# A change to a kernel

A Trainium2 kernel in Tile for eight cores. Each change is traced through the code before it is run; then its result is given, and at the end why.

## The reference

~~~python
import numpy as np
import jax
import jax.numpy as jnp
def _softmax(x, axis=-1):
    return jax.nn.softmax(x, axis=axis)
def _gelu(x):
    return jax.nn.gelu(x, approximate=True)
def _silu(x):
    return jax.nn.silu(x)
def _sigmoid(x):
    return jax.nn.sigmoid(x)
def _layernorm(x, axis=-1, eps=1e-05):
    m = jnp.mean(x, axis=axis, keepdims=True)
    v = jnp.var(x, axis=axis, keepdims=True)
    return (x - m) / jnp.sqrt(v + eps)
def _scatter_add(tgt, idx, src, axis=0):
    return tgt.at[idx].add(src)
def _segment_sum(src, seg, n):
    return jax.ops.segment_sum(src, seg, n)
kernel_name = 'mk_seq_preln_d1_jaxref_r8_8e1583'
def setup_float32(seed: int=0):
    np.random.seed(seed)
    _w = jnp.asarray
    def _L0_attn_setup():
        import jax, jax.numpy as jnp
        import numpy as np
        import math
        D_MODEL = 128
        N_HEADS = 16
        HEAD_DIM = D_MODEL // N_HEADS
        def rotary_embedding(dim, seq_len):
            inv_freq = 1.0 / 10000.0 ** (jnp.arange(0, dim, 2, dtype=jnp.float32) / dim)
            t = jnp.arange(seq_len, dtype=jnp.float32)
            freqs = t[:, None] * inv_freq[None, :]
            return jnp.concatenate((freqs, freqs), axis=-1)
        def apply_rope(x, rope):
            x1 = x[..., ::2]
            x2 = x[..., 1::2]
            ang = rope[..., ::2]
            c, s = (jnp.cos(ang), jnp.sin(ang))
            o1 = x1 * c - x2 * s
            o2 = x1 * s + x2 * c
            return jnp.stack((o1, o2), axis=-1).reshape(x.shape)
        key = jax.random.key(0)
        ks = jax.random.split(key, 9)
        d = D_MODEL
        sc = 1.0 / math.sqrt(d)
        return {'x': jax.random.normal(ks[0], (2, 256, d), dtype=jnp.float32), 'Wq': jax.random.normal(ks[1], (d, d), dtype=jnp.float32) * sc, 'bq': jax.random.normal(ks[2], (d,), dtype=jnp.float32) * 0.02, 'Wk': jax.random.normal(ks[3], (d, d), dtype=jnp.float32) * sc, 'bk': jax.random.normal(ks[4], (d,), dtype=jnp.float32) * 0.02, 'Wv': jax.random.normal(ks[5], (d, d), dtype=jnp.float32) * sc, 'bv': jax.random.normal(ks[6], (d,), dtype=jnp.float32) * 0.02, 'Wo': jax.random.normal(ks[7], (d, d), dtype=jnp.float32) * sc, 'bo': jax.random.normal(ks[8], (d,), dtype=jnp.float32) * 0.02}
    _L0_attn_in = _L0_attn_setup()
    def _L0_ffn_setup():
        import jax, jax.numpy as jnp
        import numpy as np
        D_MODEL, FF_DIM = (128, 256)
        N_SHARED, N_ROUTED, TOP_K = (1, 8, 2)
        BATCH, SEQ = (2, 256)
        key = jax.random.key(0)
        ks = jax.random.split(key, 8)
        init = lambda k, shape: jax.random.normal(k, shape, jnp.float32) * 0.02
        x = jax.random.normal(ks[0], (BATCH, SEQ, D_MODEL), jnp.float32)
        Wg = init(ks[1], (D_MODEL, N_ROUTED))
        Ws1 = init(ks[2], (D_MODEL, FF_DIM))
        Ws3 = init(ks[3], (D_MODEL, FF_DIM))
        Ws2 = init(ks[4], (FF_DIM, D_MODEL))
        We1 = init(ks[5], (N_ROUTED, D_MODEL, FF_DIM))
        We3 = init(ks[6], (N_ROUTED, D_MODEL, FF_DIM))
        We2 = init(ks[7], (N_ROUTED, FF_DIM, D_MODEL))
        return {'x': x, 'Wg': Wg, 'Ws1': Ws1, 'Ws3': Ws3, 'Ws2': Ws2, 'We1': We1, 'We3': We3, 'We2': We2}
    _L0_ffn_in = _L0_ffn_setup()
    _d = {'L0_attn_x': _L0_attn_in['x'], 'L0_attn_Wq': _L0_attn_in['Wq'], 'L0_attn_bq': _L0_attn_in['bq'], 'L0_attn_Wk': _L0_attn_in['Wk'], 'L0_attn_bk': _L0_attn_in['bk'], 'L0_attn_Wv': _L0_attn_in['Wv'], 'L0_attn_bv': _L0_attn_in['bv'], 'L0_attn_Wo': _L0_attn_in['Wo'], 'L0_attn_bo': _L0_attn_in['bo'], 'L0_ffn_Wg': _L0_ffn_in['Wg'], 'L0_ffn_Ws1': _L0_ffn_in['Ws1'], 'L0_ffn_Ws3': _L0_ffn_in['Ws3'], 'L0_ffn_Ws2': _L0_ffn_in['Ws2'], 'L0_ffn_We1': _L0_ffn_in['We1'], 'L0_ffn_We3': _L0_ffn_in['We3'], 'L0_ffn_We2': _L0_ffn_in['We2']}
    _x0 = _d['L0_attn_x']
    _d['L0_attn_x'] = jax.random.normal(jax.random.fold_in(jax.random.key(0), 1), (16, 256, 128), dtype=_x0.dtype)
    del _x0
    return _d
def reference_float32(L0_attn_x, L0_attn_Wq, L0_attn_bq, L0_attn_Wk, L0_attn_bk, L0_attn_Wv, L0_attn_bv, L0_attn_Wo, L0_attn_bo, L0_ffn_Wg, L0_ffn_Ws1, L0_ffn_Ws3, L0_ffn_Ws2, L0_ffn_We1, L0_ffn_We3, L0_ffn_We2):
    def _L0_attn_ref(x, Wq, bq, Wk, bk, Wv, bv, Wo, bo):
        import jax, jax.numpy as jnp
        import numpy as np
        import math
        D_MODEL = 128
        N_HEADS = 16
        HEAD_DIM = D_MODEL // N_HEADS
        def rotary_embedding(dim, seq_len):
            inv_freq = 1.0 / 10000.0 ** (jnp.arange(0, dim, 2, dtype=jnp.float32) / dim)
            t = jnp.arange(seq_len, dtype=jnp.float32)
            freqs = t[:, None] * inv_freq[None, :]
            return jnp.concatenate((freqs, freqs), axis=-1)
        def apply_rope(x, rope):
            x1 = x[..., ::2]
            x2 = x[..., 1::2]
            ang = rope[..., ::2]
            c, s = (jnp.cos(ang), jnp.sin(ang))
            o1 = x1 * c - x2 * s
            o2 = x1 * s + x2 * c
            return jnp.stack((o1, o2), axis=-1).reshape(x.shape)
        B, S, d = x.shape
        H, Dh = (N_HEADS, HEAD_DIM)
        q = (x @ Wq + bq).reshape(B, S, H, Dh).transpose(0, 2, 1, 3)
        k = (x @ Wk + bk).reshape(B, S, H, Dh).transpose(0, 2, 1, 3)
        v = (x @ Wv + bv).reshape(B, S, H, Dh).transpose(0, 2, 1, 3)
        rope = rotary_embedding(Dh, S)
        q = apply_rope(q, rope)
        k = apply_rope(k, rope)
        scores = jnp.einsum('bhqd,bhkd->bhqk', q, k) / math.sqrt(Dh)
        attn = jax.nn.softmax(scores, axis=-1)
        out = jnp.einsum('bhqk,bhkd->bhqd', attn, v)
        out = out.transpose(0, 2, 1, 3).reshape(B, S, d)
        return out @ Wo + bo
    def _L0_ffn_ref(x, Wg, Ws1, Ws3, Ws2, We1, We3, We2):
        import jax, jax.numpy as jnp
        import numpy as np
        D_MODEL, FF_DIM = (128, 256)
        N_SHARED, N_ROUTED, TOP_K = (1, 8, 2)
        BATCH, SEQ = (2, 256)
        B, S, d = x.shape
        E = Wg.shape[1]
        xf = x.reshape(-1, d)
        T = xf.shape[0]
        gates = jax.nn.sigmoid(xf @ Wg)
        vals, idx = jax.lax.top_k(gates, TOP_K)
        vals = vals / vals.sum(axis=-1, keepdims=True)
        w = jnp.zeros((T, E), x.dtype).at[jnp.arange(T)[:, None], idx].add(vals)
        shared = jax.nn.silu(xf @ Ws1) * (xf @ Ws3) @ Ws2
        h = jax.nn.silu(jnp.einsum('td,edf->tef', xf, We1)) * jnp.einsum('td,edf->tef', xf, We3)
        routed = jnp.einsum('tef,efd,te->td', h, We2, w)
        out = (shared + routed) / (N_SHARED + TOP_K)
        return out.reshape(B, S, d)
    x = L0_attn_x
    x = x + _L0_attn_ref(_layernorm(x, axis=-1), L0_attn_Wq, L0_attn_bq, L0_attn_Wk, L0_attn_bk, L0_attn_Wv, L0_attn_bv, L0_attn_Wo, L0_attn_bo)
    x = x + _L0_ffn_ref(_layernorm(x, axis=-1), L0_ffn_Wg, L0_ffn_Ws1, L0_ffn_Ws3, L0_ffn_Ws2, L0_ffn_We1, L0_ffn_We3, L0_ffn_We2)
    return x
_drawn_inputs = setup_float32
def setup_float32(seed=0):
    import zlib
    import numpy as np
    out = dict(_drawn_inputs(seed))
    spreads = {}
    factors = {'L0_attn_bq': 8.0,
     'L0_attn_bk': 8.0,
     'L0_attn_bo': 2.721,
     'L0_ffn_Wg': 8.0,
     'L0_ffn_Ws1': 8.0,
     'L0_ffn_Ws3': 8.0,
     'L0_ffn_Ws2': 8.0,
     'L0_ffn_We1': 8.0,
     'L0_ffn_We3': 8.0,
     'L0_ffn_We2': 8.0}
    for name, (base, spread) in spreads.items():
        noise = np.random.default_rng([zlib.crc32(name.encode()), seed]).standard_normal(out[name].shape)
        drawn = base * np.exp(spread * noise) if base else spread * noise
        out[name] = jnp.asarray(drawn.astype(out[name].dtype))
    for name, factor in factors.items():
        out[name] = (out[name] * factor).astype(out[name].dtype)
    return out
def setup_inputs():
    return {k: jnp.asarray(v).astype(jnp.bfloat16) for k, v in setup_float32(0).items()}
def reference(**inputs):
    out = reference_float32(**{k: v.astype(jnp.float32) for k, v in inputs.items()})
    return jax.tree.map(lambda v: v.astype(jnp.bfloat16), out)
~~~

## The kernel

This version passes the check below.

~~~python
import numpy as np
from concourse import mybir
BF = mybir.dt.bfloat16
HF = mybir.dt.float16
F32 = mybir.dt.float32
ACT = mybir.ActivationFunctionType
OP = mybir.AluOpType
ET = mybir.EngineType
H, DH, S, D, FF, E = 16, 8, 256, 128, 256, 8
SCALE = 1.0 / float(np.sqrt(DH))
def input_shard_spec():
    return {"L0_attn_x": (("core_a", "core_b", "hbm"), None, None)}
def _constants():
    p = np.arange(128)
    t = np.arange(2)
    pos = (2 * p[None, :] + t[:, None]).reshape(-1).astype(np.float32)
    inv = (1.0 / 10000.0 ** (np.arange(0, DH, 2, dtype=np.float32) / DH)).astype(np.float32)
    pair = (p % 8) // 2
    freq = np.where(pair % 2 == 0, inv[0], inv[2]).astype(np.float32)
    ang = freq[:, None] * pos[None, :]
    sign = np.where(p % 2 == 0, -1.0, 1.0).astype(np.float32)
    mask = np.zeros((128, 4), np.float32)
    mask[p, (p % 32) // 8] = 1.0
    return np.concatenate([np.eye(128, dtype=np.float32), mask, np.cos(ang), np.sin(ang) * sign[:, None]],
                          axis=1).astype(np.float16)
def kernel(tc, ins, outs):
    nc = tc.nc
    V, A, G, T, SP = nc.vector, nc.scalar, nc.gpsimd, nc.tensor, nc.sync
    x = ins["L0_attn_x"]
    out = outs[0]
    cb_d = nc.inline_tensor(_constants(), name="cb_tab")
    with tc.sbuf_pool(name="const", bufs=1) as cp, tc.sbuf_pool(name="work", bufs=2) as wp, \
            tc.psum_pool(name="pM", bufs=2) as pM, tc.psum_pool(name="pA", bufs=1) as pA, \
            tc.manual_schedule(engines={ET.PE, ET.Activation, ET.DVE, ET.Pool, ET.SP}):
        xs = cp.tile([128, 2, 2, 128], BF, name="xs")
        cb = cp.tile([128, 132], HF, name="cb")
        rope = cp.tile([128, 2, 256], HF, name="rope")
        W = {n: cp.tile([128, 128], BF, name="W" + n) for n in "qkvo"}
        brow = cp.tile([128, 4, 128], BF, name="brow")
        Wg = cp.tile([128, 8], BF, name="Wg")
        W1 = cp.tile([128, 9, 256], BF, name="W1")
        W3 = cp.tile([128, 9, 256], BF, name="W3")
        W2 = cp.tile([128, 9, 2, 128], BF, name="W2")
        def ldx(s):
            SP.dma_start(out=xs[:, s], in_=x[s, :, :].rearrange("(p t) d -> p t d", t=2))
        def ldw(n):
            SP.dma_start(out=W[n][:], in_=ins["L0_attn_W" + n][:, :])
        ldx(0)
        SP.dma_start(out=cb[:], in_=cb_d[:, 0:132])
        ldw("k")
        ldw("q")
        SP.dma_start(out=rope[:].rearrange("p a b -> p (a b)"), in_=cb_d[:, 132:644])
        ldw("v")
        ldx(1)
        ldw("o")
        SP.dma_start(out=Wg[:], in_=ins["L0_ffn_Wg"][:, :])
        SP.dma_start(out=W1[:, 8], in_=ins["L0_ffn_Ws1"][:, :])
        SP.dma_start(out=W3[:, 8], in_=ins["L0_ffn_Ws3"][:, :])
        SP.dma_start(out=W2[:, 8], in_=ins["L0_ffn_Ws2"][:, :].rearrange("(p c) d -> p c d", c=2))
        for h in range(2):
            es = slice(4 * h, 4 * h + 4)
            SP.dma_start(out=W1[:, es], in_=ins["L0_ffn_We1"][es].rearrange("e d f -> d e f"))
            SP.dma_start(out=W3[:, es], in_=ins["L0_ffn_We3"][es].rearrange("e d f -> d e f"))
            SP.dma_start(out=W2[:, es], in_=ins["L0_ffn_We2"][es].rearrange("e (p c) d -> p e c d", c=2))
        ident = cb[:, 0:128]
        warm = cp.tile([128, 128], BF, name="warm")
        tiny = cp.tile([128, 4], F32, name="tiny")
        V.memset(warm[:], 0.0)
        V.memset(tiny[:], 1.0)
        eps = cp.tile([128, 1], F32, name="eps")
        V.memset(eps[:], 1e-5)
        V.memset(brow[:], 0.0)
        A.activation(tiny[:, 2:3], tiny[:, 0:1], ACT.Sqrt)
        for i, n in enumerate("kqvo"):
            G.dma_start(out=brow[0:1, i], in_=ins["L0_attn_b" + n][:].unsqueeze(0))
        ones = cp.tile([128, 256], HF, name="ones")
        G.memset(ones[:], 1.0)
        mhalf = cp.tile([128, 2], F32, name="mhalf")
        G.memset(mhalf[:], -0.5)
        mask = cp.tile([128, 4, 256], HF, name="mask")
        Wsw = {n: cp.tile([128, 128], BF, name="Wsw" + n) for n in "kq"}
        bsw = cp.tile([128, 2, 128], BF, name="bsw")
        G.memset(bsw[:], 0.0)
        def swaps(n, i):
            d2 = Wsw[n][:].rearrange("p (a b) -> p a b", b=2)
            s2 = W[n][:].rearrange("p (a b) -> p a b", b=2)
            bd = bsw[0:1, i].rearrange("p (a b) -> p a b", b=2)
            bs = brow[0:1, i].rearrange("p (a b) -> p a b", b=2)
            for b in range(2):
                G.tensor_copy(d2[:, :, b], s2[:, :, 1 - b])
            for b in range(2):
                G.tensor_copy(bd[:, :, b], bs[:, :, 1 - b])
        swaps("k", 0)
        swaps("q", 1)
        G.tensor_copy(mask[:], cb[:, 128:132].unsqueeze(2).to_broadcast([128, 4, 256]))
        va = cp.tile([128, 2, 2, 16, 9], HF, name="va")
        G.memset(va[:, :, :, :, 8], 1.0)
        gt = [cp.tile([128, 2, 16], F32, name="gt%d" % s) for s in range(2)]
        rp = [cp.tile([128, 2, 8], F32, name="rp%d" % s) for s in range(2)]
        for s in range(2):
            for i in range(8):
                G.memset(gt[s][:, :, 8 + i:9 + i], -1.0 - i)
                if i < 6:
                    G.memset(rp[s][:, :, 2 + i:3 + i], -1.0 - i)
        def pm(name="pm"):
            return pM.tile([128, 512], F32, name="pm")
        warm4 = warm[:].unsqueeze(1).to_broadcast([128, 4, 128])
        wps = pm()
        for _ in range(6):
            T.matmul(wps[:], warm[:], warm4, start=True, stop=True)
        xn = [cp.tile([128, 2, 128], HF, name="xn%d" % s) for s in range(2)]
        xnT = [cp.tile([128, 256], HF, name="xnT%d" % s) for s in range(2)]
        rot = {n: [cp.tile([128, 256], HF, name="rot%s%d" % (n, s)) for s in range(2)] for n in "kq"}
        qm = [cp.tile([128, 4, 256], HF, name="qm%d" % s) for s in range(2)]
        mv1 = [cp.tile([128, 2, 2], F32, name="mv1%d" % s) for s in range(2)]
        rs1 = [cp.tile([128, 2], F32, name="rs1%d" % s) for s in range(2)]
        def stats1(s):
            mv, rs = mv1[s], rs1[s]
            st = wp.tile([128, 2, 6], F32, name="st1")
            for t in range(2):
                V.bn_stats(st[:, t], xs[:, s, t])
            for t in range(2):
                V.bn_aggr(mv[:, t], st[:, t])
            if s == 0:
                sd = wp.tile([128, 2], F32, name="sd")
                A.activation(sd[:], mv[:, :, 1], ACT.Sqrt, bias=eps[:])
                A.activation(tiny[:, 3:4], tiny[:, 0:1], ACT.Exp)
                V.reciprocal(rs[:], sd[:])
            else:
                ve = wp.tile([128, 2], F32, name="ve")
                V.tensor_scalar(ve[:], mv[:, :, 1], 1e-5, None, OP.add)
                G.tensor_tensor(rs[:], ve[:], mhalf[:], OP.pow)
        def norm1(s):
            for t in range(2):
                V.tensor_scalar(xn[s][:, t], xs[:, s, t], mv1[s][:, t, 0:1], rs1[s][:, t:t + 1], OP.subtract, OP.mult)
        def trans(src, dst, eng=None):
            p = pm()
            pb = p[:].bitcast(HF)
            for t in range(2):
                T.transpose(pb[:, t * 128:(t + 1) * 128], src(t), ident)
            if eng is A:
                A.copy(dst[:], pb[:, 0:256])
            else:
                V.tensor_copy(dst[:], pb[:, 0:256])
        def xT(s):
            trans(lambda t: xn[s][:, t], xnT[s])
        pp = {}
        def proj_b(n, s):
            i = "kq".index(n)
            p = pp[n, s] = pm()
            T.matmul(p[:, 0:256], brow[:, i], ones[:], start=True, stop=False, skip_group_check=True)
            T.matmul(p[:, 256:512], bsw[:, i], ones[:], start=False, stop=False, skip_group_check=True)
        def proj_w(n, s):
            p = pp[n, s]
            T.matmul(p[:, 0:256], W[n][:], xnT[s][:], start=False, stop=True, skip_group_check=True)
            T.matmul(p[:, 256:512], Wsw[n][:], xnT[s][:], start=False, stop=True, skip_group_check=True)
        rr = {}
        def ropem(n, s, a, b):
            if (n, s) not in rr:
                rr[n, s] = wp.tile([128, 2, 256], HF, name="r")
            r = rr[n, s]
            pv_ = pp[n, s][:].rearrange("p (h c) -> p h c", h=2)
            V.tensor_tensor(r[:, :, a:b], pv_[:, :, a:b], rope[:, :, a:b], OP.mult)
        def ropea(n, s, a, b):
            r = rr[n, s]
            V.tensor_tensor(rot[n][s][:, a:b], r[:, 0, a:b], r[:, 1, a:b], OP.add)
        def qmask(s, jp):
            V.tensor_tensor(qm[s][:, 2 * jp:2 * jp + 2],
                            rot["q"][s][:].unsqueeze(1).to_broadcast([128, 2, 256]),
                            mask[:, 2 * jp:2 * jp + 2], OP.mult)
        def vproj(s, eng=None):
            p = pm()
            for t in range(2):
                o = p[:, t * 128:(t + 1) * 128]
                T.matmul(o, ones[:, 0:128], brow[:, 2], start=(t == 0), stop=False, skip_group_check=True)
                T.matmul(o, xnT[s][:, t * 128:(t + 1) * 128], W["v"][:], start=False, stop=True,
                         skip_group_check=True)
            (A.copy if eng is A else V.tensor_copy)(
                va[:, s, :, :, 0:8], p[:, 0:256].rearrange("p (t h e) -> p t h e", t=2, h=16))
        oT = [cp.tile([128, 256], HF, name="oT%d" % s) for s in range(2)]
        xn2T = [cp.tile([128, 256], HF, name="xn2T%d" % s) for s in range(2)]
        xw = [cp.tile([128, 9, 256], BF, name="xw%d" % s) for s in range(2)]
        o_ = [cp.tile([128, 2, 16, 8], HF, name="o%d" % s) for s in range(2)]
        xn2 = [cp.tile([128, 2, 128], HF, name="xn2%d" % s) for s in range(2)]
        w = [cp.tile([128, 2, 8], HF, name="w%d" % s) for s in range(2)]
        wT = [cp.tile([16, 128], HF, name="wT%d" % s) for s in range(2)]
        wd = [nc.dram_tensor("wd%d" % s, [16, 128], HF) for s in range(2)]
        wB = [cp.tile([128, 2, 8, 128], HF, name="wB%d" % s) for s in range(2)]
        outsb = cp.tile([128, 2, 2, 128], BF, name="outsb")
        every = [cp.tile([128, 8, n], BF, name="every%d" % i) for i, n in enumerate((256, 128, 128))]
        acc = [pA.tile([128, 512], F32, name="acc%d" % s) for s in range(2)]
        pv = [acc[s][:, 0:288].rearrange("p (t h e) -> p t h e", t=2, h=16) for s in range(2)]
        st2 = {}
        def resid(p, s, t, first, stop):
            T.matmul(p, ident, xs[:, s, t], start=first, stop=False, skip_group_check=True)
            T.matmul(p, ones[:, 0:128], brow[:, 3], start=False, stop=False, skip_group_check=True)
            T.matmul(p, oT[s][:, t * 128:(t + 1) * 128], W["o"][:], start=False, stop=stop, skip_group_check=True)
        def m_rec(s):
            rc = wp.tile([128, 2, 16], F32, name="rc")
            V.reciprocal(rc[:], pv[s][:, :, :, 8])
            st2["rc", s] = rc
        def m_norm(s):
            rc = st2["rc", s]
            V.tensor_tensor(o_[s][:], pv[s][:, :, :, 0:8], rc[:].unsqueeze(3).to_broadcast([128, 2, 16, 8]),
                            OP.mult)
        def m_oT(s, eng=None):
            trans(lambda t: o_[s][:, t].rearrange("p h e -> p (h e)"), oT[s], eng)
        def m_wo(s):
            p = pm()
            for t in range(2):
                resid(p[:, t * 128:(t + 1) * 128], s, t, t == 0, True)
            st2["p", s] = p
        def m_stats(s):
            p = st2["p", s]
            mv = wp.tile([128, 2, 2], F32, name="mv2")
            st = wp.tile([128, 2, 6], F32, name="st2")
            for t in range(2):
                V.bn_stats(st[:, t], p[:, t * 128:(t + 1) * 128])
            for t in range(2):
                V.bn_aggr(mv[:, t], st[:, t])
            ve = wp.tile([128, 2], F32, name="ve")
            V.tensor_scalar(ve[:], mv[:, :, 1], 1e-5, None, OP.add)
            rs = wp.tile([128, 2], F32, name="rs2")
            G.tensor_tensor(rs[:], ve[:], mhalf[:], OP.pow)
            st2["mv", s] = (mv, rs)
        def m_xn2(s):
            p = st2["p", s]
            mv, rs = st2["mv", s]
            for t in range(2):
                V.tensor_scalar(xn2[s][:, t], p[:, t * 128:(t + 1) * 128], mv[:, t, 0:1], rs[:, t:t + 1],
                                OP.subtract, OP.mult)
        def m_x2T(s, eng=None):
            trans(lambda t: xn2[s][:, t], xn2T[s], eng)
            G.tensor_scalar(xw[s][:, 8], xn2T[s][:], 1.0 / 3.0, None, OP.mult)
        def m_gate(s):
            pg = pm()
            for t in range(2):
                T.matmul(pg[:, t * 8:(t + 1) * 8], xn2T[s][:, t * 128:(t + 1) * 128], Wg[:],
                         start=(t == 0), stop=True, skip_group_check=True)
            st2["g", s] = pg
        def m_top2(s):
            pg = st2["g", s]
            g8 = gt[s][:, :, 0:8]
            if s == 0:
                eg = wp.tile([128, 16], F32, name="eg")
                A.activation(eg[:], pg[:, 0:16], ACT.Exp, scale=-1.0)
                e1 = wp.tile([128, 16], F32, name="e1")
                V.tensor_scalar(e1[:], eg[:], 1.0, None, OP.add)
                V.reciprocal(g8, e1[:].rearrange("p (t e) -> p t e", t=2))
            else:
                z0 = wp.tile([128, 16], F32, name="z0")
                V.tensor_scalar(z0[:], pg[:, 0:16], 1e-20, None, OP.is_lt)
                z = wp.tile([128, 16], F32, name="eg")
                V.scalar_tensor_tensor(z[:], pg[:, 0:16], -1e-20, z0[:], OP.is_gt, OP.mult)
                x1 = wp.tile([128, 16], F32, name="e1")
                V.scalar_tensor_tensor(x1[:], z[:], 2e-20, pg[:, 0:16], OP.mult, OP.add)
                sg = wp.tile([128, 16], F32, name="sg")
                A.activation(sg[:], x1[:], ACT.Silu)
                rx = wp.tile([128, 16], F32, name="rx")
                V.reciprocal(rx[:], x1[:])
                V.tensor_tensor(g8, sg[:].rearrange("p (t e) -> p t e", t=2),
                                rx[:].rearrange("p (t e) -> p t e", t=2), OP.mult)
            m8 = wp.tile([128, 2, 8], F32, name="m8")
            for t in range(2):
                V.max(m8[:, t], gt[s][:, t, 0:8])
            V.tensor_copy(rp[s][:, :, 0:2], m8[:, :, 0:2])
            den = wp.tile([128, 2], F32, name="den")
            V.tensor_tensor(den[:], m8[:, :, 0], m8[:, :, 1], OP.add)
            rep = wp.tile([128, 2, 16], F32, name="rep")
            for t in range(2):
                V.match_replace(rep[:, t], rp[s][:, t], gt[s][:, t], 0.0)
            d3 = wp.tile([128, 2], F32, name="d3")
            V.tensor_scalar(d3[:], den[:], 3.0, None, OP.mult)
            df = wp.tile([128, 2, 8], F32, name="df")
            V.tensor_tensor(df[:], g8, rep[:, :, 0:8], OP.subtract)
            rd = wp.tile([128, 2], F32, name="rd")
            V.reciprocal(rd[:], d3[:])
            V.tensor_tensor(w[s][:], df[:], rd[:].unsqueeze(2).to_broadcast([128, 2, 8]), OP.mult)
        def m_wT(s):
            p = pm()
            pb = p[:].bitcast(HF)
            T.transpose(pb[0:16, 0:128], w[s][:].rearrange("p t e -> p (t e)"), ident)
            A.copy(wT[s][:], pb[0:16, 0:128])
            SP.dma_start(out=wd[s][:, :], in_=wT[s][:])
            SP.dma_start(out=wB[s][:].rearrange("p t e n -> p (t e n)"),
                         in_=wd[s][:, :].flatten().unsqueeze(0).to_broadcast([128, 2048]))
        def x_pool(s, e0, e1, eng):
            for t in range(2):
                eng.tensor_tensor(xw[s][:, e0:e1, t * 128:(t + 1) * 128], wB[s][:, t, e0:e1],
                                  xn2T[s][:, t * 128:(t + 1) * 128].unsqueeze(1).to_broadcast([128, e1 - e0, 128]),
                                  OP.mult)
        def m_xw(s, ep):
            pw = pM.tile([128, 2, 256], F32, name="pm")
            for ei in range(2):
                for t in range(2):
                    e = 2 * ep + ei
                    T.matmul(pw[:, ei, t * 128:(t + 1) * 128], w[s][:, t, e:e + 1].to_broadcast([128, 128]),
                             ident, start=True, stop=True, skip_group_check=True)
            V.tensor_tensor(xw[s][:, 2 * ep:2 * ep + 2], pw[:],
                            xn2T[s][:].unsqueeze(1).to_broadcast([128, 2, 256]), OP.mult)
        stats1(0)
        norm1(0)
        proj_b("k", 0)
        xT(0)
        proj_w("k", 0)
        ropem("k", 0, 0, 128)
        proj_b("q", 0)
        proj_w("q", 0)
        ropea("k", 0, 0, 128)
        ropem("q", 0, 0, 256)
        ropea("q", 0, 0, 256)
        qmask(0, 0)
        ropem("k", 0, 128, 256)
        ropea("k", 0, 128, 256)
        qmask(0, 1)
        vproj(0, A)
        units = [(s, gp, jp, kt) for s in range(2) for jp in range(2) for kt in range(2) for gp in range(2)]
        with tc.psum_pool(name="pS", bufs=2) as pS:
            ps_ = {}
            pe_ = {}
            def score(i):
                s, gp, jp, kt = units[i]
                ps = pS.tile([128, 2, 2, 256], F32, name="ps")
                for gi in range(2):
                    g = 2 * gp + gi
                    T.matmul(ps[:, gi], rot["k"][s][32 * g:32 * g + 32, kt * 128:(kt + 1) * 128],
                             qm[s][32 * g:32 * g + 32, 2 * jp:2 * jp + 2, :],
                             start=True, stop=True, tile_position=(32 * g, 0))
                ps_[i] = ps
            def expo(i):
                pe = wp.tile([128, 2, 2, 256], BF, name="pe", bufs=3)
                A.activation(pe[:], ps_[i][:], ACT.Exp, scale=SCALE)
                pe_[i] = pe
            def pvmm(i):
                s, gp, jp, kt = units[i]
                for gi in range(2):
                    for ji in range(2):
                        h = 4 * (2 * gp + gi) + 2 * jp + ji
                        for qt in range(2):
                            T.matmul(pv[s][:, qt, h], pe_[i][:, gi, ji, qt * 128:(qt + 1) * 128],
                                     va[:, s, kt, h], start=(i % 8 == 0 and gi + ji + qt == 0),
                                     stop=(kt == 1), skip_group_check=True)
            def filler(i, n=2):
                s = units[i][0]
                for _ in range(n):
                    T.matmul(acc[s][:, 288:512].rearrange("p (a b) -> p a b", b=112), warm[:],
                             warm[:, 0:112].unsqueeze(1).to_broadcast([128, 2, 112]),
                             start=False, stop=True, skip_group_check=True)
            F2 = lambda i: (lambda: filler(i, 2))
            extra = {
                0: [lambda: stats1(1), lambda: norm1(1)],
                1: [F2(0)],
                2: [F2(1), lambda: xT(1)],
                3: [lambda: proj_b("k", 1), lambda: proj_w("k", 1), lambda: ropem("k", 1, 0, 256),
                    lambda: ropea("k", 1, 0, 256)],
                4: [lambda: proj_b("q", 1), lambda: proj_w("q", 1), lambda: ropem("q", 1, 0, 256),
                    lambda: ropea("q", 1, 0, 256), lambda: qmask(1, 0), lambda: qmask(1, 1)],
                5: [lambda: vproj(1)],
                6: [F2(5)],
                7: [F2(6)],
                8: [lambda: m_rec(0), lambda: m_norm(0)],
                9: [F2(8), lambda: m_oT(0)],
                10: [lambda: m_wo(0), lambda: m_stats(0)],
                11: [F2(10), lambda: m_xn2(0)],
                12: [F2(11), lambda: m_x2T(0)],
                13: [F2(12), lambda: m_gate(0), lambda: m_top2(0)],
                14: [F2(13)],
                15: [F2(14), lambda: m_wT(0), lambda: m_xw(0, 0), lambda: m_xw(0, 1)],
            }
            score(0)
            score(1)
            for i in range(16):
                expo(i)
                if i + 2 < 16:
                    score(i + 2)
                if i > 0:
                    pvmm(i - 1)
                for f in extra.get(i, ()):
                    f()
            pvmm(15)
        A.activation(tiny[:, 2:3], tiny[:, 0:1], ACT.Silu)
        order = [(0, 0, 256, (e,)) for e in (8, 0, 1, 2, 3, 4, 5, 6, 7)]
        for t in range(2):
            order += [(1, t * 128, 128, es) for es in ((8, 0), (1, 2), (3, 4), (5, 6), (7,))]
        NU = len(order)
        y_ = {}
        h1_, h3_, h_ = {}, {}, {}
        with tc.psum_pool(name="pH", bufs=2) as pH:
            def fill(i, Wt, src, name):
                s, n0, nt, es = order[i]
                p = pH.tile([128, 512], F32, name=name)
                v = p[:, 0:len(es) * 2 * nt].rearrange("p (e c n) -> p e c n", e=len(es), c=2)
                for ei, e in enumerate(es):
                    for c in range(2):
                        T.matmul(v[:, ei, c], Wt[:, e].rearrange("p (m c) -> p c m", c=2)[:, c],
                                 src(s, e)[:, n0:n0 + nt], start=True, stop=True, skip_group_check=True)
                return p
            def fill1(i):
                h1_[i] = fill(i, W1, lambda s, e: xn2T[s], "h1")
            def fill3(i):
                h3_[i] = fill(i, W3, lambda s, e: xw[s][:, e], "h3")
            def act(i):
                s, n0, nt, es = order[i]
                n = len(es) * 2 * nt
                sl = wp.tile([128, 512], BF, name="sl", bufs=3)
                A.activation(sl[:, 0:n], h1_[i][:, 0:n], ACT.Silu)
                h = wp.tile([128, 512], BF, name="h", bufs=3)
                V.tensor_tensor(h[:, 0:n], h3_[i][:, 0:n], sl[:, 0:n], OP.mult)
                h_[i] = h[:, 0:n].rearrange("p (e c n) -> p e c n", e=len(es), c=2)
            def ymm(i):
                s, n0, nt, es = order[i]
                if es[0] == 8 and n0 == 0:
                    y_[s] = pA.tile([128, 2, 128], F32, name="acc%d" % s)
                for t in range(nt // 128):
                    tt = n0 // 128 + t
                    if es[0] == 8:
                        resid(y_[s][:, tt], s, tt, tt == 0, False)
                    for ei, e in enumerate(es):
                        for c in range(2):
                            T.matmul(y_[s][:, tt], h_[i][:, ei, c, t * 128:(t + 1) * 128], W2[:, e, c],
                                     start=False, stop=(e == 7 and c == 1), skip_group_check=True)
            def send(k):
                s, t0, nt = ((0, 0, 2), (1, 0, 1), (1, 1, 1))[k]
                V.tensor_copy(outsb[:, s, t0:t0 + nt], y_[s][:, t0:t0 + nt])
                with tc.collective(replica_groups=[list(range(8))], shared_outs=[every[k][:]], sems=1) as cc:
                    (recv,) = cc.sems
                    inc = cc.remote_dma_broadcast_einops(
                        every[k][:], outsb[:, s, t0:t0 + nt].rearrange("p t d -> p (t d)"), remote_sem=recv,
                        repeat="R p f -> S p R f")
                    cc.wait_inc(recv, inc, acquire=[every[k][:]])
                o = out[:, :, :].rearrange("(r s) (p t) d -> s p r t d", s=2, t=2)[s]
                SP.dma_start(out=o[:, :, t0:t0 + nt], in_=every[k][:].rearrange("p r (t d) -> p r t d", t=nt))
            extra2 = {
                0: [lambda: m_rec(1), lambda: m_norm(1)],
                1: [lambda: m_oT(1, A)],
                2: [lambda: m_wo(1), lambda: m_stats(1)],
                3: [lambda: x_pool(0, 4, 6, G), lambda: m_xn2(1)],
                4: [lambda: m_x2T(1, A), lambda: x_pool(0, 6, 8, G)],
                5: [lambda: m_gate(1), lambda: m_top2(1)],
                6: [lambda: m_xw(1, 0)],
                7: [lambda: m_xw(1, 1)],
                9: [lambda: m_xw(1, 2), lambda: send(0)],
                10: [lambda: m_xw(1, 3)],
                14: [lambda: send(1)],
            }
            fill1(0)
            fill3(0)
            for i in range(NU):
                act(i)
                if i + 1 < NU:
                    fill1(i + 1)
                    fill3(i + 1)
                if i > 0:
                    ymm(i - 1)
                for f in extra2.get(i, ()):
                    f()
            ymm(NU - 1)
            send(2)
~~~

## The check

Each version is built for the chip and then run in the instruction-level simulator with its race detector on. The run must end, and the outputs must be finite and agree with the reference within bounds. A version can fail by a data race, a semaphore race, a deadlock, NaN or inf, wrong values, a read of memory that it has not written, or a refusal by the build. The simulator fills memory that was never written with NaN and refuses most reads of bytes that still belong to an earlier tile. Tile gives a tile its slot at its first write; tiles of one tag take their slots in the order in which the code first writes them, while other ready work may be reordered; a deadlock over slots is found when the kernel is built.

## Change 1, to the kernel above

~~~diff
--- before.py
+++ after.py
@@ -52,7 +52,23 @@
         SP.dma_start(out=rope[:].rearrange("p a b -> p (a b)"), in_=cb_d[:, 132:644])
         ldw("v")
         ldx(1)
+        ident = cb[:, 0:128]
+        warm = cp.tile([128, 128], BF, name="warm")
+        tiny = cp.tile([128, 4], F32, name="tiny")
+        eps = cp.tile([128, 1], F32, name="eps")
+        ones = cp.tile([128, 256], HF, name="ones")
+        mhalf = cp.tile([128, 2], F32, name="mhalf")
+        va = cp.tile([128, 2, 2, 16, 9], HF, name="va")
+        mask = cp.tile([128, 4, 256], HF, name="mask")
+        Wsw = {n: cp.tile([128, 128], BF, name="Wsw" + n) for n in "kq"}
+        bsw = cp.tile([128, 2, 128], BF, name="bsw")
+        V.memset(brow[:, 0:2], 0.0)
+        V.memset(brow[:, 2:4], 0.0)
+        for i, n in enumerate("kq"):
+            G.dma_start(out=brow[0:1, i], in_=ins["L0_attn_b" + n][:].unsqueeze(0))
+        SP.dma_start(out=brow[0:1, 2], in_=ins["L0_attn_bv"][:].unsqueeze(0))
         ldw("o")
+        SP.dma_start(out=brow[0:1, 3], in_=ins["L0_attn_bo"][:].unsqueeze(0))
         SP.dma_start(out=Wg[:], in_=ins["L0_ffn_Wg"][:, :])
         SP.dma_start(out=W1[:, 8], in_=ins["L0_ffn_Ws1"][:, :])
         SP.dma_start(out=W3[:, 8], in_=ins["L0_ffn_Ws3"][:, :])
@@ -62,39 +78,25 @@
             SP.dma_start(out=W1[:, es], in_=ins["L0_ffn_We1"][es].rearrange("e d f -> d e f"))
             SP.dma_start(out=W3[:, es], in_=ins["L0_ffn_We3"][es].rearrange("e d f -> d e f"))
             SP.dma_start(out=W2[:, es], in_=ins["L0_ffn_We2"][es].rearrange("e (p c) d -> p e c d", c=2))
-        ident = cb[:, 0:128]
-        warm = cp.tile([128, 128], BF, name="warm")
-        tiny = cp.tile([128, 4], F32, name="tiny")
         V.memset(warm[:], 0.0)
         V.memset(tiny[:], 1.0)
-        eps = cp.tile([128, 1], F32, name="eps")
         V.memset(eps[:], 1e-5)
-        V.memset(brow[:], 0.0)
+        V.memset(bsw[:], 0.0)
+        V.memset(ones[:], 1.0)
+        V.memset(mhalf[:], -0.5)
+        V.memset(va[:, :, :, :, 8], 1.0)
         A.activation(tiny[:, 2:3], tiny[:, 0:1], ACT.Sqrt)
-        for i, n in enumerate("kqvo"):
-            G.dma_start(out=brow[0:1, i], in_=ins["L0_attn_b" + n][:].unsqueeze(0))
-        ones = cp.tile([128, 256], HF, name="ones")
-        G.memset(ones[:], 1.0)
-        mhalf = cp.tile([128, 2], F32, name="mhalf")
-        G.memset(mhalf[:], -0.5)
-        mask = cp.tile([128, 4, 256], HF, name="mask")
-        Wsw = {n: cp.tile([128, 128], BF, name="Wsw" + n) for n in "kq"}
-        bsw = cp.tile([128, 2, 128], BF, name="bsw")
-        G.memset(bsw[:], 0.0)
-        def swaps(n, i):
+        def swap_w(n, eng):
             d2 = Wsw[n][:].rearrange("p (a b) -> p a b", b=2)
             s2 = W[n][:].rearrange("p (a b) -> p a b", b=2)
-            bd = bsw[0:1, i].rearrange("p (a b) -> p a b", b=2)
-            bs = brow[0:1, i].rearrange("p (a b) -> p a b", b=2)
             for b in range(2):
-                G.tensor_copy(d2[:, :, b], s2[:, :, 1 - b])
-            for b in range(2):
-                G.tensor_copy(bd[:, :, b], bs[:, :, 1 - b])
-        swaps("k", 0)
-        swaps("q", 1)
+                eng.tensor_copy(d2[:, :, b], s2[:, :, 1 - b])
+        bd = bsw[0:1].rearrange("p i (a b) -> p i a b", b=2)
+        bs = brow[0:1, 0:2].rearrange("p i (a b) -> p i a b", b=2)
+        for b in range(2):
+            G.tensor_copy(bd[:, :, :, b], bs[:, :, :, 1 - b])
+        swap_w("k", G)
         G.tensor_copy(mask[:], cb[:, 128:132].unsqueeze(2).to_broadcast([128, 4, 256]))
-        va = cp.tile([128, 2, 2, 16, 9], HF, name="va")
-        G.memset(va[:, :, :, :, 8], 1.0)
         gt = [cp.tile([128, 2, 16], F32, name="gt%d" % s) for s in range(2)]
         rp = [cp.tile([128, 2, 8], F32, name="rp%d" % s) for s in range(2)]
         for s in range(2):
@@ -106,8 +108,11 @@
             return pM.tile([128, 512], F32, name="pm")
         warm4 = warm[:].unsqueeze(1).to_broadcast([128, 4, 128])
         wps = pm()
-        for _ in range(6):
-            T.matmul(wps[:], warm[:], warm4, start=True, stop=True)
+        def warmup(n):
+            for _ in range(n):
+                T.matmul(wps[:], warm[:], warm4, start=True, stop=True)
+        warmup(6)
+        acc = [pA.tile([128, 512], F32, name="acc%d" % s) for s in range(2)]
         xn = [cp.tile([128, 2, 128], HF, name="xn%d" % s) for s in range(2)]
         xnT = [cp.tile([128, 256], HF, name="xnT%d" % s) for s in range(2)]
         rot = {n: [cp.tile([128, 256], HF, name="rot%s%d" % (n, s)) for s in range(2)] for n in "kq"}
@@ -147,7 +152,7 @@
         pp = {}
         def proj_b(n, s):
             i = "kq".index(n)
-            p = pp[n, s] = pm()
+            p = pp[n, s] = pm() if s else acc[1 - i]
             T.matmul(p[:, 0:256], brow[:, i], ones[:], start=True, stop=False, skip_group_check=True)
             T.matmul(p[:, 256:512], bsw[:, i], ones[:], start=False, stop=False, skip_group_check=True)
         def proj_w(n, s):
@@ -188,7 +193,6 @@
         wB = [cp.tile([128, 2, 8, 128], HF, name="wB%d" % s) for s in range(2)]
         outsb = cp.tile([128, 2, 2, 128], BF, name="outsb")
         every = [cp.tile([128, 8, n], BF, name="every%d" % i) for i, n in enumerate((256, 128, 128))]
-        acc = [pA.tile([128, 512], F32, name="acc%d" % s) for s in range(2)]
         pv = [acc[s][:, 0:288].rearrange("p (t h e) -> p t h e", t=2, h=16) for s in range(2)]
         st2 = {}
         def resid(p, s, t, first, stop):
@@ -301,11 +305,13 @@
         stats1(0)
         norm1(0)
         proj_b("k", 0)
+        proj_b("q", 0)
         xT(0)
+        swap_w("q", V)
+        warmup(1)
         proj_w("k", 0)
+        proj_w("q", 0)
         ropem("k", 0, 0, 128)
-        proj_b("q", 0)
-        proj_w("q", 0)
         ropea("k", 0, 0, 128)
         ropem("q", 0, 0, 256)
         ropea("q", 0, 0, 256)
@@ -314,6 +320,7 @@
         ropea("k", 0, 128, 256)
         qmask(0, 1)
         vproj(0, A)
+        warmup(6)
         units = [(s, gp, jp, kt) for s in range(2) for jp in range(2) for kt in range(2) for gp in range(2)]
         with tc.psum_pool(name="pS", bufs=2) as pS:
             ps_ = {}
@@ -340,13 +347,13 @@
                             T.matmul(pv[s][:, qt, h], pe_[i][:, gi, ji, qt * 128:(qt + 1) * 128],
                                      va[:, s, kt, h], start=(i % 8 == 0 and gi + ji + qt == 0),
                                      stop=(kt == 1), skip_group_check=True)
-            def filler(i, n=2):
+            def filler(i, n=3):
                 s = units[i][0]
                 for _ in range(n):
                     T.matmul(acc[s][:, 288:512].rearrange("p (a b) -> p a b", b=112), warm[:],
                              warm[:, 0:112].unsqueeze(1).to_broadcast([128, 2, 112]),
                              start=False, stop=True, skip_group_check=True)
-            F2 = lambda i: (lambda: filler(i, 2))
+            F2 = lambda i: (lambda: filler(i, 3))
             extra = {
                 0: [lambda: stats1(1), lambda: norm1(1)],
                 1: [F2(0)],
@@ -363,9 +370,9 @@
                 10: [lambda: m_wo(0), lambda: m_stats(0)],
                 11: [F2(10), lambda: m_xn2(0)],
                 12: [F2(11), lambda: m_x2T(0)],
-                13: [F2(12), lambda: m_gate(0), lambda: m_top2(0)],
+                13: [F2(12), lambda: m_gate(0)],
                 14: [F2(13)],
-                15: [F2(14), lambda: m_wT(0), lambda: m_xw(0, 0), lambda: m_xw(0, 1)],
+                15: [F2(14), lambda: m_top2(0)],
             }
             score(0)
             score(1)
@@ -431,7 +438,7 @@
                 o = out[:, :, :].rearrange("(r s) (p t) d -> s p r t d", s=2, t=2)[s]
                 SP.dma_start(out=o[:, :, t0:t0 + nt], in_=every[k][:].rearrange("p r (t d) -> p r t d", t=nt))
             extra2 = {
-                0: [lambda: m_rec(1), lambda: m_norm(1)],
+                0: [lambda: m_rec(1), lambda: m_norm(1), lambda: m_xw(0, 1)],
                 1: [lambda: m_oT(1, A)],
                 2: [lambda: m_wo(1), lambda: m_stats(1)],
                 3: [lambda: x_pool(0, 4, 6, G), lambda: m_xn2(1)],
@@ -445,6 +452,8 @@
             }
             fill1(0)
             fill3(0)
+            m_wT(0)
+            m_xw(0, 0)
             for i in range(NU):
                 act(i)
                 if i + 1 < NU:
~~~

### Trace

**Step 1. Hunks in order.**
- Hunk 1: `ident`, `warm`, `tiny`, `eps`, `ones`, `mhalf`, `va`, `mask`, `Wsw`, `bsw` are created earlier. `brow` is zeroed by two VectorE memsets. The k and q biases stay on GpSimd DMAs, while bv and bo move to SP.
- Hunk 2: memsets of `bsw`, `ones`, `mhalf` and `va[..., 8]` move from G to V. `swaps` splits into a joint bias swap on G and `swap_w(n, eng)`.
- Hunk 3: `warmup(n)` can write `wps` again later. `acc` is created earlier.
- Hunks 4 and 5: `proj_b` uses `acc[1 - i]` for s=0, and the old `acc` line goes.
- Hunks 6 and 7: both `proj_b` calls come before `xT(0)`; `swap_w("q", V)`, `warmup(1)` and a later `warmup(6)` are added.
- Hunk 8: fillers go from 2 to 3.
- Hunks 9 to 11: `m_top2(0)` moves from 13 to 15; `m_wT(0)` and `m_xw(0, 0)` follow `fill3(0)`; `m_xw(0, 1)` goes to `extra2[0]`.

**Step 2. Who writes `brow` before each read?** `V.memset(brow[:, 0:2], 0.0)` and `V.memset(brow[:, 2:4], 0.0)` cover rows 0..3 of the tile. They are the first V instructions and wait for nothing. The DMAs write `brow[0:1, 0]` and `brow[0:1, 1]` from G, and `brow[0:1, 2]` and `brow[0:1, 3]` from SP. Each overlaps a memset, so Tile makes the DMA wait for it. SP holds at bv until V has done its second memset; V depends on nothing from SP at that point, so no cycle. Source and destination are both bf16, so there is no cast, which the Trainium skill's DMA page reserves for GpSimd. Readers: `brow[0:1, 0:2]` in the bias swap on G, `brow[:, i]` in `proj_b` for i=0,1, `brow[:, 2]` in `vproj`, `brow[:, 3]` in `resid`. The index map "kqvo" is kept.

**Step 3. Are the moved constants and swaps complete and legal?** `bsw` is zeroed on V, then `G.tensor_copy(bd[:, :, :, b], bs[:, :, :, 1 - b])` copies [1,2,64] for b=0 and 1. Every even slot takes the odd one and the reverse, for k and q together. Both operands are in SBUF. `swap_w("k", G)` fills both halves of `Wsw["k"]`; `swap_w("q", V)` fills `Wsw["q"]`, and is written before `proj_w("q", 0)`, its first reader. `ones`, `mhalf` and `va[..., 8]` are written on V ahead of `stats1(0)`, with all readers later. `mask` still has its copy on G from `cb`. All bytes have writers.

**Step 4. Does the longer life of `wps` starve pM?** pM has two slots under tag "pm". `warmup(6)` gives `wps` slot 0. The next pm tile is the one in `xT(0)`: slot 1, freed once `V.tensor_copy(dst[:], ...)` is done. `warmup(1)` still writes slot 0. `vproj(0, A)` is the third tile, and `wps` is not yet free because `warmup(6)` is written after it. If slots went strictly round, vproj would wait for slot 0 and PE would never reach that warmup. Does the allocator go round? The language describes a free pool. The earlier code also settles it: its order was wps, pk, xT, pq, and pq was first written while pk still awaited `ropem("k", 0, 128, 256)`, which lies behind `ropem("q", 0, ...)` on V. A strict rotation would have put pq on pk's slot and hung. So vproj takes slot 1 after the xT copy, which depends only on earlier PE work. After `warmup(6)` slot 0 is free for `xT(1)` at i=2. This is no deadlock.

**Step 5. `acc` as projection bank.** k (i=0) goes to `acc[1]`, q (i=1) to `acc[0]`; both are 2 KiB, one bank each, so the two open groups do not share a bank. In each, the first matmul has start=True on columns 0:256 and clears the bank's bits; the second, start=False on 256:512, finds them clear and overwrites, as the Trainium skill's PSUM page states. `proj_w` then adds. `xT(0)` between them writes a pm bank, so it cannot clear these bits.

Later, pvmm(0) at i=1 has start at gi=ji=qt=0, again clearing all bits of `acc[0]`. The remaining heads overwrite and then add at kt=1. Fillers touch 288:512 with start=False. Could one add onto q's leftover numbers? filler(0) runs in `extra[1]`, after pvmm(0), so its first write overwrites. For `acc[1]`, pvmm(8) at i=9 precedes filler(8) in `extra[9]`. Neither region is read by `pv`, which ends at 288.

WAR: pvmm(0) overwrites `acc[0]` after `ropem("q", 0, 0, 256)` read it. It is the same tile, so Tile orders PE behind V. `acc[1]` is read by both k ropem calls long before i=9.

**Step 6. Start-up order across engines.** PE: proj_b k, proj_b q, transposes, warmup(1), proj_w k, proj_w q, vproj, warmup(6). V: stats1, norm1, xT copy, swap q, ropem k first half, ropea, ropem q, and so on. proj_w k needs the xT copy and G's swap; proj_w q needs V's swap, which waits only on the q load. Each wait of V on PE points at earlier PE work and each wait of PE on V at earlier V work. `proj_w("k", 0)`, whose result the first `ropem` reads, now sits behind `proj_b("q", 0)` and `warmup(1)` on PE, which costs time only.

**Step 7. `m_top2(0)` at 15.** The pg tile from `m_gate(0)` at 13 holds one pm slot through i=15. Between, nothing asks for pm at 14. `m_x2T(0)`'s tile at 12 is already released after its copy. The Exp on A reads pg after expo(15) in A's order, then V writes `w[0]`. Readers of `w[0]` are `m_wT(0)` and `m_xw(0, 0)`, both written later.

**Step 8. Second phase, `xw[0]`.** `fill1(0)` and `fill3(0)` use e=8, whose `xw[0][:, 8]` comes from `m_x2T(0)`. `m_wT(0)` then `m_xw(0, 0)` take pm slots; A does the wT copy before `act(0)`. At i=0, `fill3(1)` reads e=0: written by `m_xw(0, 0)`. At i=1, `fill3(2)` reads e=1: the same call. At i=2, `fill3(3)` reads e=2: `m_xw(0, 1)` in `extra2[0]`. At i=3, `fill3(4)` reads e=3: the same. At i=4, e=4 comes from `x_pool(0, 4, 6, G)` in `extra2[3]`; at i=6, e=6 from the pool call in `extra2[4]`. `wB[0]` is filled by the SP pair inside `m_wT(0)`, written before.

V order there: top2, the xw00 multiply, act(0)'s multiply, m_rec(1), m_norm(1), the xw01 multiply. PE's `fill1(2)` needs act(0), which does not wait on xw01. The third pm tile, for xw01, waits only for the wT copy or the xw00 multiply. No cycle appears. m_xw has one PSUM input, `pw[:]`, within VectorE's rule.

**Step 9. Reuse of `acc` by `y_`.** `y_[0]` is first written in ymm(0) at i=1; `acc[0]`'s last reader is `m_norm(0)` at i=8. `y_[1]` is first written in ymm(9) at i=10, after `m_norm(1)`. PSUM totals stay at 2+2+4 banks, and no SBUF tile is new.

**Step 10. Weighing.** The riskiest access is `acc` carrying the first projections; it is closed by `start=(i % 8 == 0 and gi + ji + qt == 0)` coming before every filler. Next is `wps` holding a pm slot across vproj, closed by free-pool allocation. No fault was found, so the forecast is a pass.

Verdict before the run: it passes the check (chance of passing: 90 in 100).

### Result

The version passed the check.

## Why change 1 passed

A near version gave wrong values:

~~~text
AssertionError: relative error 1.473197e-01 > 2e-2
assert 0.14731966381439252 < 0.02
~~~

From that version to this one:

~~~diff
--- before.py
+++ after.py
@@ -53,4 +53,18 @@
         ldw("v")
         ldx(1)
+        ident = cb[:, 0:128]
+        warm = cp.tile([128, 128], BF, name="warm")
+        tiny = cp.tile([128, 4], F32, name="tiny")
+        eps = cp.tile([128, 1], F32, name="eps")
+        ones = cp.tile([128, 256], HF, name="ones")
+        mhalf = cp.tile([128, 2], F32, name="mhalf")
+        va = cp.tile([128, 2, 2, 16, 9], HF, name="va")
+        mask = cp.tile([128, 4, 256], HF, name="mask")
+        Wsw = {n: cp.tile([128, 128], BF, name="Wsw" + n) for n in "kq"}
+        bsw = cp.tile([128, 2, 128], BF, name="bsw")
+        V.memset(brow[:, 0:2], 0.0)
+        V.memset(brow[:, 2:4], 0.0)
+        for i, n in enumerate("kq"):
+            G.dma_start(out=brow[0:1, i], in_=ins["L0_attn_b" + n][:].unsqueeze(0))
         SP.dma_start(out=brow[0:1, 2], in_=ins["L0_attn_bv"][:].unsqueeze(0))
         ldw("o")
@@ -65,20 +79,7 @@
             SP.dma_start(out=W3[:, es], in_=ins["L0_ffn_We3"][es].rearrange("e d f -> d e f"))
             SP.dma_start(out=W2[:, es], in_=ins["L0_ffn_We2"][es].rearrange("e (p c) d -> p e c d", c=2))
-        ident = cb[:, 0:128]
-        warm = cp.tile([128, 128], BF, name="warm")
-        tiny = cp.tile([128, 4], F32, name="tiny")
-        eps = cp.tile([128, 1], F32, name="eps")
-        ones = cp.tile([128, 256], HF, name="ones")
-        mhalf = cp.tile([128, 2], F32, name="mhalf")
-        va = cp.tile([128, 2, 2, 16, 9], HF, name="va")
-        mask = cp.tile([128, 4, 256], HF, name="mask")
-        Wsw = {n: cp.tile([128, 128], BF, name="Wsw" + n) for n in "kq"}
-        bsw = cp.tile([128, 2, 128], BF, name="bsw")
-        for i, n in enumerate("kq"):
-            G.dma_start(out=brow[0:1, i], in_=ins["L0_attn_b" + n][:].unsqueeze(0))
         V.memset(warm[:], 0.0)
         V.memset(tiny[:], 1.0)
         V.memset(eps[:], 1e-5)
-        V.memset(brow[:], 0.0)
         V.memset(bsw[:], 0.0)
         V.memset(ones[:], 1.0)
~~~

The easiest break is the order of two kinds of write to `brow`. Each bias DMA fills one row on partition 0, and a memset zeroes the rest. The code orders them by position: `V.memset(brow[:, 0:2], 0.0)` and `V.memset(brow[:, 2:4], 0.0)` stand before all four DMAs, so Tile, which follows write-after-write dependencies in traced order, makes each DMA wait for its memset.

In the near version the k and q DMAs on G and the bv and bo DMAs on SP all stood above one `V.memset(brow[:], 0.0)`. Tile honoured that order too: the memset came last and set every bias to zero. The later copy from `bs` to `bd` then put zeros into `bsw`, and `proj_b`, `vproj` and `resid` added nothing. Everything stayed finite, synchronised and initialised, so only the comparison complained: relative error 0.147 against 0.02. The differing lines do little else than move tile creations, the k/q DMAs and the memset, so the tie is tight.

The rule comes from the code together with Tile's dependency tracking: the last write in program order stands. The message gives only the size of the error. The other new risk, the first projections in `acc`, is covered by the start flag of the first matmul that `proj_b`, and later `pvmm`, issues into each bank, which clears that bank's bits.

On a chip. No chip run of this version is shown, and a pass in the simulator leaves that open.

The trace in hindsight. The forecast was right. Step 2 decided it: it asked who writes `brow` and found the memsets ahead of the DMAs, with each DMA waiting. It did not spell out that the opposite order would silently zero the biases, which is what the near version did. Step 7's list of the readers of `w[0]` is incomplete: `m_xw(0, 1)` reads it too, and is also written later, so its conclusion holds. The pass settles the doubt of step 4 for this build: `wps` kept across `vproj(0, A)` gives no slot deadlock, as its free-pool argument from the earlier order wps, pk, xT, pq had concluded. It also supports steps 5 and 8 on the reuse of `acc` and the order of the `xw[0]` writes in the simulator. No step rested on left-out lines.

To carry over. When a DMA into part of a tile is moved, check that the memset covering those bytes still comes before it in program order: Tile will faithfully order a later memset after the DMA and erase the data without any race or NaN.
